# A change to a kernel

A Trainium2 kernel in Tile for eight cores. Each change is traced through the code before it is run; then its result is given, and at the end why.

## The inputs

From the reference program:

~~~python
kernel_name = 'mk_flamingo_gated_d1_seqx_r4_cf50c5'
~~~

The reference program's inputs, by name, type and shape, before any split over the cores:

~~~text
x: bfloat16 [8, 256, 512]
ctx_2048: bfloat16 [8, 256, 512]
g_xattn: bfloat16 [1]
g_ffn: bfloat16 [1]
L0_xattn_Wq: bfloat16 [512, 512]
L0_xattn_Wk: bfloat16 [128, 512]
L0_xattn_Wv: bfloat16 [128, 512]
L0_xattn_Wfc: bfloat16 [512, 512]
L0_xattn_bfc: bfloat16 [512]
L0_ffn_router_weight: bfloat16 [8, 512]
L0_ffn_sh_gate: bfloat16 [2048, 512]
L0_ffn_sh_up: bfloat16 [2048, 512]
L0_ffn_sh_down: bfloat16 [512, 2048]
L0_ffn_r_gate: bfloat16 [256, 512]
L0_ffn_r_up: bfloat16 [256, 512]
L0_ffn_r_down: bfloat16 [512, 256]
~~~

## The kernel

This version passes the check below.

~~~python
from concourse import mybir
from concourse.masks import make_identity
from concourse.replica_groups import get_cc_xor_peer_info
BF = mybir.dt.bfloat16
F32 = mybir.dt.float32
I32 = mybir.dt.int32
AF = mybir.ActivationFunctionType
OP = mybir.AluOpType
AX = mybir.AxisListType
ALL = ("core_a", "core_b", "hbm")
SHIFT = 0.3
PAD = 12
S_LO, S_HI = 1e-30, 1e30
def input_shard_spec():
    return {
        "x": (ALL, None, None),
        "ctx_2048": (ALL, None, None),
        "L0_xattn_Wfc": (ALL, None),
        "L0_ffn_sh_gate": (ALL, None),
        "L0_ffn_sh_up": (ALL, None),
        "L0_ffn_sh_down": (None, ALL),
        "L0_ffn_r_gate": (ALL, None),
        "L0_ffn_r_up": (ALL, None),
        "L0_ffn_r_down": (ALL, None),
    }
def kernel(tc, ins, outs):
    nc = tc.nc
    out = outs[0]
    from contextlib import ExitStack
    PE, ACT, DVE, POOL = mybir.EngineType.PE, mybir.EngineType.Activation, mybir.EngineType.DVE, mybir.EngineType.Pool
    with ExitStack() as ctx:
        cst = ctx.enter_context(tc.sbuf_pool(name="cst", bufs=1))
        wk = ctx.enter_context(tc.sbuf_pool(name="wk", bufs=2))
        ps = ctx.enter_context(tc.psum_pool(name="ps", bufs=1))
        def T(shape, dt, name):
            return cst.tile(shape, dt, name=name)
        def bank(tag, shape, dt=F32, bufs=1):
            return ps.tile(list(shape), dt, name=tag, tag=tag, bufs=bufs)
        SC = lambda shape=(128, 2, 512), dt=F32: bank("sc", shape, dt, bufs=2)
        GU = lambda shape=(128, 512), dt=F32: bank("gu", shape, dt, bufs=2)
        M = lambda shape=(128, 512), dt=F32: bank("m", shape, dt)
        DN = lambda shape=(128, 512), dt=F32: bank("dn", shape, dt)
        cs = lambda c: slice(c * 128, (c + 1) * 128)
        ctx.enter_context(tc.manual_schedule(engines={PE, ACT, DVE, POOL}))
        x_sb = T([128, 2, 512], BF, "x_sb")
        ctx_sb = T([128, 2, 512], BF, "ctx_sb")
        wk_sb = T([128, 512], BF, "wk_sb")
        wv_sb = T([128, 512], BF, "wv_sb")
        wq_sb = T([128, 4, 512], BF, "wq_sb")
        fc_sb = T([64, 512], BF, "fc_sb")
        g_sb = T([128, 2, 512], BF, "g_sb")
        u_sb = T([128, 2, 512], BF, "u_sb")
        d_sb = T([128, 4, 256], BF, "d_sb")
        rg_sb = T([32, 512], BF, "rg_sb")
        ru_sb = T([32, 512], BF, "ru_sb")
        rd_sb = T([64, 256], BF, "rd_sb")
        rt_sb = T([8, 512], BF, "rt_sb")
        bfc_sb = T([128, 512], BF, "bfc_sb")
        gx_sb = T([128, 2], BF, "gx_sb")
        xv = ins["x"][0].rearrange("(t p) d -> p t d", p=128)
        wqv = ins["L0_xattn_Wq"].rearrange("(b p) d -> p b d", p=128)
        gv = ins["L0_ffn_sh_gate"].rearrange("(b p) d -> p b d", p=128)
        uv = ins["L0_ffn_sh_up"].rearrange("(b p) d -> p b d", p=128)
        sp, aq = nc.sync.dma_start, nc.scalar.dma_start
        sp(out=x_sb[:, 0], in_=xv[:, 0])
        aq(out=wq_sb[:, 0:2], in_=wqv[:, 0:2])
        sp(out=wk_sb[:], in_=ins["L0_xattn_Wk"][:, :])
        aq(out=ctx_sb[:], in_=ins["ctx_2048"][0].rearrange("(t p) d -> p t d", p=128))
        sp(out=x_sb[:, 1], in_=xv[:, 1])
        sp(out=fc_sb[:], in_=ins["L0_xattn_Wfc"][:, :])
        sp(out=rg_sb[:], in_=ins["L0_ffn_r_gate"][:, :])
        sp(out=ru_sb[:], in_=ins["L0_ffn_r_up"][:, :])
        sp(out=g_sb[:, 0], in_=gv[:, 0])
        sp(out=u_sb[:, 0], in_=uv[:, 0])
        sp(out=wq_sb[:, 2:4], in_=wqv[:, 2:4])
        sp(out=wv_sb[:], in_=ins["L0_xattn_Wv"][:, :])
        sp(out=gx_sb[:, 0:1], in_=ins["g_xattn"][:].partition_broadcast(128))
        sp(out=gx_sb[:, 1:2], in_=ins["g_ffn"][:].partition_broadcast(128))
        sp(out=g_sb[:, 1], in_=gv[:, 1])
        sp(out=u_sb[:, 1], in_=uv[:, 1])
        sp(out=d_sb[:], in_=ins["L0_ffn_sh_down"].rearrange("(b p) d -> p b d", p=128))
        sp(out=rd_sb[:], in_=ins["L0_ffn_r_down"][:, :])
        sp(out=rt_sb[:], in_=ins["L0_ffn_router_weight"][:, :])
        sp(out=bfc_sb[:], in_=ins["L0_xattn_bfc"][:].partition_broadcast(128))
        wz = T([128, 512], BF, "wz")
        nc.vector.memset(wz[:].bitcast(F32), 0.0)
        mhalf = T([128, 1], F32, "mhalf")
        nc.vector.memset(mhalf[:], -0.5)
        warm = T([128, 1], F32, "warm")
        nc.scalar.activation(warm[:], mhalf[:], AF.Exp)
        ones = T([128, 128], BF, "ones")
        nc.gpsimd.memset(ones[:], 1.0)
        ident = T([128, 128], BF, "ident")
        make_identity(nc, ident[:])
        va = T([128, 2, 8, 17], BF, "va")
        nc.gpsimd.memset(va[:], 1.0)
        ak = T([128, 1], F32, "ak")
        nc.vector.tensor_reduce(ak[:], ident[:].rearrange("p (j e) -> p j e", e=32)[:, :, 0:16], axis=AX.XY, op=OP.add)
        lo = T([128, 1], F32, "lo")
        nc.vector.tensor_scalar(lo[:], ak[:], -1e38, None, op0=OP.mult)
        nk = T([128, 1], F32, "nk")
        nc.vector.tensor_scalar(nk[:], ak[:], 3 * SHIFT, -2 * SHIFT, op0=OP.mult, op1=OP.add)
        wqT = T([128, 4, 2, 4, 128], BF, "wqT")
        wkT = T([128, 4, 2, 128], BF, "wkT")
        wvT = T([128, 4, 128], BF, "wvT")
        V, A, G = nc.vector.tensor_copy, nc.scalar.copy, nc.gpsimd.tensor_copy
        def ln_stats(src, tagp):
            st = wk.tile([128, 6], F32, name=tagp + "st")
            nc.vector.bn_stats(st[:], src)
            mv = wk.tile([128, 2], F32, name=tagp + "mv")
            nc.vector.bn_aggr(mv[:], st[:])
            ve = wk.tile([128, 1], F32, name=tagp + "ve")
            nc.vector.tensor_scalar(ve[:], mv[:, 1:2], 1e-5, None, op0=OP.add)
            rs = wk.tile([128, 1], F32, name=tagp + "rs")
            nc.gpsimd.tensor_tensor(rs[:], ve[:], mhalf[:], op=OP.pow)
            return mv, rs
        def ln_apply(dst, src, mv, rs):
            nc.vector.tensor_scalar(dst, src, mv[:, 0:1], rs[:], op0=OP.subtract, op1=OP.mult)
        ctxT = T([128, 4, 256], BF, "ctxT")
        xn = T([128, 2, 512], BF, "xn")
        xnT = T([128, 2, 4, 128], BF, "xnT")
        kT = T([128, 2, 256], BF, "kT")
        qT = T([128, 2, 2, 512], BF, "qT")
        def wq_T(b, pt):
            for c in range(4):
                nc.tensor.transpose(pt[:, c, :], wq_sb[:, b, cs(c)], ident[:])
        def wq_cp(b, pt, cp):
            for jj in range(2):
                g = 2 * b + jj
                s, j = g // 4, g % 4
                cp(wqT[:, :, s, :, 32 * j:32 * j + 32].rearrange("p c h (r d) -> p c h r d", d=16),
                   pt[:, :, 64 * jj:64 * jj + 64].rearrange("p c (h o d) -> p c h o d", o=1, d=16).broadcast_to([128, 4, 4, 2, 16]))
        def T4(pt, src, cols=4):
            for c in range(cols):
                nc.tensor.transpose(pt[:, c, :], src[:, cs(c)], ident[:])
        def q_mm(s, t, pq, hhs=range(4)):
            for hh in hhs:
                for c in range(4):
                    nc.tensor.matmul(pq[:, cs(hh)], wqT[:, c, s, hh, :], xnT[:, t, c, :], start=(c == 0), stop=(c == 3))
        def q_cp(s, t, pq, c=slice(0, 512)):
            nc.vector.tensor_scalar(qT[:, s, t, c], pq[:, c], 0.25, lo[:], op0=OP.mult, op1=OP.max)
        def k_mm(s, pk):
            for c in range(4):
                nc.tensor.matmul(pk[:], wkT[:, c, s, :], ctxT[:, c, :], start=(c == 0), stop=(c == 3))
        def k_cp(s, pk, act):
            km = wk.tile([128, 1], F32, name="km")
            nc.vector.tensor_reduce(km[:], pk[:], axis=AX.X, op=OP.max, apply_absolute_value=True)
            kb = wk.tile([128, 1], F32, name="kb")
            nc.vector.tensor_tensor(kb[:], km[:], nk[:], op=OP.mult)
            if act:
                nc.scalar.activation(kT[:, s, :], pk[:], AF.Identity, bias=kb[:], scale=ak[:])
            else:
                nc.vector.tensor_scalar(kT[:, s, :], pk[:], ak[:], kb[:], op0=OP.mult, op1=OP.add)
        def heat(tile_, n):
            for _ in range(n):
                nc.tensor.matmul(tile_, ones[:], wz[:, 0:tile_.shape[-1]], start=True, stop=True)
        P = [T([128, 2, 4, 4, 128], BF, f"P{s}") for s in range(2)]
        at = [T([128, 512], BF, f"at{t}") for t in range(2)]
        aT = [T([128, 4, 128], BF, f"aT{t}") for t in range(2)]
        den = T([128, 4, 16], F32, "den")
        def p2_tile(t, s, k, mT=None, hot=0):
            kt, jp = k // 2, k % 2
            sc = SC()
            heat(sc[:, 0, :], hot)
            for i in range(2):
                j = 2 * jp + i
                r = slice(32 * j, 32 * j + 32)
                nc.tensor.matmul(sc[:, i, :], kT[r, s, cs(kt)], qT[r, s, t, :], start=True, stop=(mT is None))
                if mT is not None:
                    nc.tensor.matmul(sc[:, i, :], ones[r, :], mT[r], start=False, stop=True)
            nc.scalar.activation(P[s][:, kt, 2 * jp:2 * jp + 2].rearrange("p j h q -> p (j h q)"),
                                 sc[:].rearrange("p i n -> p (i n)"), AF.Exp)
        def av(t, s, pool=None):
            po = (pool or M)([128, 16, 17])
            for j in range(4):
                for hh in range(4):
                    for kt in range(2):
                        nc.tensor.matmul(po[:, 4 * j + hh, :], P[s][:, kt, j, hh, :], va[:, kt, 4 * s + j, :],
                                         start=(kt == 0), stop=(kt == 1))
            rc = den[:, 2 * t + s, :].rearrange("p (h o) -> p h o", o=1)
            nc.vector.reciprocal(rc, po[:, :, 16:17])
            nc.vector.tensor_tensor(at[t][:, s * 256:(s + 1) * 256].rearrange("p (h d) -> p h d", d=16),
                                    po[:, :, 0:16], rc.broadcast_to([128, 16, 16]), op=OP.mult)
        def at_T(t, s, pool, cp):
            pa = pool([128, 2, 128], BF)
            T4(pa, at[t][:, s * 256:(s + 1) * 256], 2)
            cp(aT[t][:, 2 * s:2 * s + 2, :], pa[:])
        pA = T([128, 512], BF, "pA")
        pB = T([128, 1024], BF, "pB")
        pC = T([128, 1024], BF, "pC")
        pD = T([128, 1152], BF, "pD")
        aA = T([128, 8, 512], BF, "aA")
        aB = T([128, 8, 1024], BF, "aB")
        aC = T([128, 8, 1024], BF, "aC")
        aD = T([128, 8, 1152], BF, "aD")
        rtT = T([128, 4, 8], BF, "rtT")
        def tr(groups, cps, pool=None):
            pt = (pool or GU)([128, sum(n * len(srcs) for _, srcs, n in groups)], BF)
            o = 0
            for _, srcs, n in groups:
                for sap in srcs:
                    nc.tensor.transpose(pt[:, o:o + n], sap, ident[0:n, 0:n])
                    o += n
            o = 0
            for (dst, srcs, n), cp in zip(groups, cps):
                if cp is not None:
                    cp(dst, pt[:, o:o + n * len(srcs)])
                o += n * len(srcs)
        def send(a, p):
            with tc.collective(replica_groups=[list(range(8))], shared_outs=[a[:]], sems=1) as cc:
                inc = cc.remote_dma_broadcast_einops(a[:], p[:], remote_sem=cc.sems[0], repeat="R p f -> S p R f")
                cc.wait_inc(cc.sems[0], inc, acquire=[a[:]])
        C4 = lambda t_: [t_[:, cs(c)] for c in range(4)]
        cv = lambda a, o, c, n: a[:, :, o:o + c * n].rearrange("p r (c n) -> p r c n", c=c)
        fcw = cv(aA, 0, 4, 64)
        rgw, ruw = cv(aA, 256, 4, 32), cv(aA, 384, 4, 32)
        gw = [cv(aB, 0, 4, 128), cv(aC, 0, 4, 128)]
        uw = [cv(aB, 512, 4, 128), cv(aC, 512, 4, 128)]
        dw = aD[:, :, 0:1024]
        rdw = cv(aD, 1024, 2, 64)
        rgp = T([128, 2, 4, 128], BF, "rgp")
        rup = T([128, 2, 4, 128], BF, "rup")
        x1 = T([128, 2, 512], F32, "x1")
        xn2T = T([128, 2, 4, 128], BF, "xn2T")
        tg = T([128, 2], F32, "tg")
        tgh = T([128, 1], F32, "tgh")
        bt = T([128, 512], F32, "bt")
        xb = T([128, 2, 512], F32, "xb")
        def fc_mm(t, s, pf):
            for c in (2 * s, 2 * s + 1):
                nc.tensor.matmul(pf[:], aT[t][:, c, :], fcw[:, :, c, :], start=(c == 0), stop=(c == 3))
        def chain1(t, pf):
            nc.vector.scalar_tensor_tensor(x1[:, t, :], pf[:].rearrange("p r n -> p (r n)"), tg[:, 0:1], xb[:, t, :], op0=OP.mult, op1=OP.add)
            return ln_stats(x1[:, t, :], "l2")
        def chain2(t, ln):
            xn2 = wk.tile([128, 512], BF, name="xn2")
            ln_apply(xn2[:], x1[:, t, :], *ln)
            return xn2
        def chain3(t, xn2, pool):
            pa = pool([128, 4, 128], BF)
            T4(pa, xn2)
            V(xn2T[:, t], pa[:])
        ys = [T([128, 8, 512], BF, f"ys{t}") for t in range(2)]
        yh = [T([128, 8, 256], BF, f"yh{i}") for i in range(2)]
        hs = [[T([128, 2, 128], BF, f"h{t}{k}") for k in range(9)] for t in range(2)]
        cw = [T([128, 1], F32, f"cw{t}") for t in range(2)]
        rhs = lambda t, c: xn2T[:, t, c, :]
        def router(t):
            pl = M([128, 8])
            for c in range(4):
                nc.tensor.matmul(pl[:], rhs(t, c), rtT[:, c, :], start=(c == 0), stop=(c == 3))
            top = wk.tile([128, 8], F32, name="top")
            nc.vector.max(top[:], pl[:])
            nt = wk.tile([128, 1], F32, name="nt")
            nc.vector.tensor_scalar(nt[:], top[:, 0:1], -1.0, None, op0=OP.mult)
            e2 = wk.tile([128, 2], F32, name="e2")
            sm = wk.tile([128, 1], F32, name="sm")
            nc.scalar.activation(e2[:], top[:, 0:2], AF.Exp, bias=nt[:], accum_out=sm[:])
            def rest():
                rs = wk.tile([128, 1], F32, name="rsm")
                nc.vector.reciprocal(rs[:], sm[:])
                w2 = wk.tile([128, 2], F32, name="w2")
                nc.vector.tensor_scalar(w2[:], e2[:], rs[:], None, op0=OP.mult)
                nc.vector.tensor_reduce(cw[t][:], w2[:], axis=AX.X, op=OP.add)
                nc.vector.tensor_tensor(cw[t][:], cw[t][:], tgh[:], op=OP.mult)
            return rest
        def gu(t, k, pg):
            if k == 0:
                ws = [lambda c, w=w, q=q: w[:, q, c, :] for w in (rgp, rup) for q in range(2)]
            else:
                b, rp = (k - 1) // 4, (k - 1) % 4
                ws = [lambda c, w=w[b], r=2 * rp + i: w[:, r, c, :] for w in (gw, uw) for i in range(2)]
            for n, w in enumerate(ws):
                for c in range(4):
                    nc.tensor.matmul(pg[:, n, :], w(c), rhs(t, c), start=(c == 0), stop=(c == 3))
            th = wk.tile([128, 2, 128], F32, name="th", bufs=3)
            nc.scalar.activation(th[:], pg[:, 0:2, :], AF.Tanh, scale=0.5)
            return th, pg
        def gu2(t, k, st):
            th, pg = st
            a = wk.tile([128, 2, 128], F32, name="sa", bufs=3)
            nc.vector.scalar_tensor_tensor(a[:], th[:], 1.0, pg[:, 0:2, :], op0=OP.add, op1=OP.mult)
            nc.vector.tensor_tensor(hs[t][k][:], a[:], pg[:, 2:4, :], op=OP.mult)
        x1r = [T([128, 512], F32, f"x1r{t}") for t in range(2)]
        def dn_r(t, pd):
            for q in range(2):
                nc.tensor.matmul(pd[:], hs[t][0][:, q, :], rdw[:, :, q, :], start=(q == 0), stop=(q == 1))
            nc.vector.scalar_tensor_tensor(x1r[t][:], pd[:].rearrange("p r n -> p (r n)"), cw[t][:], x1[:, t, :], op0=OP.mult, op1=OP.add)
        def dn_s(t, k, pd):
            b, rp = (k - 1) // 4, (k - 1) % 4
            for i in range(2):
                nc.tensor.matmul(pd[:], hs[t][k][:, i, :], dw[:, 2 * rp + i, b * 512:(b + 1) * 512],
                                 start=(k == 1 and i == 0), stop=(k == 8 and i == 1))
        def dn_h(k, i2, pd):
            b, rp = (k - 1) // 4, (k - 1) % 4
            for i in range(2):
                o = b * 512 + i2 * 256
                nc.tensor.matmul(pd[:], hs[1][k][:, i, :], dw[:, 2 * rp + i, o:o + 256],
                                 start=(k == 1 and i == 0), stop=(k == 8 and i == 1))
        def end_h(pds):
            ysrc = []
            for i, pd in enumerate(pds):
                y = T([128, 256], BF, f"yo{i}")
                nc.vector.scalar_tensor_tensor(y[:], pd[:], tgh[:], x1r[1][:, i * 256:(i + 1) * 256], op0=OP.mult, op1=OP.add)
                ysrc.append(y)
            with tc.collective(replica_groups=[list(range(8))], shared_outs=[yh[0][:], yh[1][:]], sems=2) as cc:
                for arm in tc.SwitchCoreId([POOL], n=128):
                    rank = arm.logical % 8
                    peer = get_cc_xor_peer_info(arm.logical, rank, node_id_4=arm.node_id_4)
                    for i in range(2):
                        cc.remote_dma(yh[i][:, rank, :], ysrc[i][:], remote_sem=cc.sems[i], pid=peer.peer_pid,
                                      routing_id=peer.peer_routing_id, dma_engine_mask=peer.peer_dma_mask)
                    if rank == 0:
                        for i in range(2):
                            n = sum(bin(get_cc_xor_peer_info(arm.logical + r, r, node_id_4=arm.node_id_4).peer_dma_mask).count("1")
                                    for r in range(8))
                            cc.wait_inc(cc.sems[i], n, acquire=[yh[i][:]])
            for i in range(2):
                nc.sync.dma_start(out=out[:, 128:256, i * 256:(i + 1) * 256].rearrange("r p d -> p r d"), in_=yh[i][:])
        def end(t, pd):
            y = T([128, 512], BF, f"y{t}")
            nc.vector.scalar_tensor_tensor(y[:], pd[:], tgh[:], x1r[t][:], op0=OP.mult, op1=OP.add)
            send(ys[t], y)
            nc.sync.dma_start(out=out[:, t * 128:(t + 1) * 128, :].rearrange("r p d -> p r d"), in_=ys[t][:])
        G4 = (128, 4, 128)
        B4 = ([128, 4, 128], BF)
        hot = DN()
        heat(hot[:], 7)
        ln0 = ln_stats(x_sb[:, 0, :], "l1")
        q0, q1 = GU(*B4), GU(*B4)
        wq_T(0, q0)
        wq_T(1, q1)
        wq_cp(1, q1, A)
        ln_apply(xn[:, 0, :], x_sb[:, 0, :], *ln0)
        wq_cp(0, q0, V)
        pw = DN(*B4)
        T4(pw, wk_sb)
        px = M(*B4)
        T4(px, xn[:, 0, :])
        V(xnT[:, 0], px[:])
        def wk_cp(s):
            V(wkT[:, :, s, :].rearrange("p c (j r d) -> p c j r d", r=2, d=16),
              pw[:, :, 64 * s:64 * s + 64].rearrange("p c (j o d) -> p c j o d", o=1, d=16).broadcast_to([128, 4, 4, 2, 16]))
        wk_cp(0)
        pc = SC((128, 4, 256), BF)
        for c in range(4):
            for t in range(2):
                nc.tensor.transpose(pc[:, c, cs(t)], ctx_sb[:, t, cs(c)], ident[:])
        A(ctxT[:, 0:2], pc[:, 0:2])
        V(ctxT[:, 2:4], pc[:, 2:4])
        tr([(pA[:, 0:256], C4(fc_sb), 64), (pA[:, 256:512], C4(rg_sb) + C4(ru_sb), 32)], [A, A], SC)
        wk_cp(1)
        ln1 = ln_stats(x_sb[:, 1, :], "l1")
        send(aA, pA)
        pq = M()
        q_mm(0, 0, pq, (0, 1, 2))
        pk = DN((128, 256))
        k_mm(0, pk)
        q_mm(0, 0, pq, (3,))
        k_cp(0, pk, True)
        q_cp(0, 0, pq)
        ln_apply(xn[:, 1, :], x_sb[:, 1, :], *ln1)
        q2, q3 = GU(*B4), GU(*B4)
        wq_T(2, q2)
        wq_T(3, q3)
        wq_cp(2, q2, V)
        wq_cp(3, q3, V)
        nc.scalar.activation(tg[:], gx_sb[:], AF.Tanh)
        p2_tile(0, 0, 0, hot=1)
        p2_tile(0, 0, 1)
        pk = DN((128, 256))
        k_mm(1, pk)
        p2_tile(0, 0, 2)
        k_cp(1, pk, False)
        pt = GU(*B4)
        T4(pt, wv_sb)
        pq = M()
        q_mm(1, 0, pq)
        V(wvT[:], pt[:])
        q_cp(1, 0, pq)
        p2_tile(0, 0, 3)
        px = DN(*B4)
        T4(px, xn[:, 1, :])
        V(xnT[:, 1], px[:])
        tr([(pB[:], C4(g_sb[:, 0]) + C4(u_sb[:, 0]), 128)], [V])
        send(aB, pB)
        nc.gpsimd.tensor_scalar(tgh[:], tg[:, 1:2], 0.5, None, op0=OP.mult)
        nc.gpsimd.tensor_scalar(bt[:], bfc_sb[:], tg[:, 0:1], None, op0=OP.mult)
        nc.gpsimd.tensor_tensor(xb[:, 0, :], x_sb[:, 0, :], bt[:], op=OP.add)
        p2_tile(0, 1, 0)
        pv = GU([128, 2, 128])
        for kt in range(2):
            for c in range(4):
                nc.tensor.matmul(pv[:, kt, :], ctxT[:, c, cs(kt)], wvT[:, c, :], start=(c == 0), stop=(c == 3))
        V(va[:, :, :, 0:16], pv[:].rearrange("p k (g d) -> p k g d", d=16))
        p2_tile(0, 1, 1)
        pq = M()
        q_mm(0, 1, pq, (0, 1))
        p2_tile(0, 1, 2)
        q_mm(0, 1, pq, (2, 3))
        q_cp(0, 1, pq)
        p2_tile(0, 1, 3)
        av(0, 0, DN)
        tr([(pC[:], C4(g_sb[:, 1]) + C4(u_sb[:, 1]), 128)], [V])
        p2_tile(1, 0, 0)
        for q in range(2):
            nc.gpsimd.tensor_copy(rgp[:, q].rearrange("p c (r n) -> p r c n", r=4), rgw[:, 4 * q:4 * q + 4])
            nc.gpsimd.tensor_copy(rup[:, q].rearrange("p c (r n) -> p r c n", r=4), ruw[:, 4 * q:4 * q + 4])
        at_T(0, 0, GU, V)
        p2_tile(1, 0, 1)
        av(0, 1)
        pf0 = DN((128, 8, 64))
        fc_mm(0, 0, pf0)
        p2_tile(1, 0, 2)
        pq = M()
        q_mm(1, 1, pq, (0, 1))
        at_T(0, 1, GU, V)
        fc_mm(0, 1, pf0)
        q_cp(1, 1, pq, slice(0, 256))
        ln = chain1(0, pf0)
        q_mm(1, 1, pq, (2, 3))
        q_cp(1, 1, pq, slice(256, 512))
        send(aC, pC)
        nc.gpsimd.tensor_tensor(xb[:, 1, :], x_sb[:, 1, :], bt[:], op=OP.add)
        for y in yh:
            nc.gpsimd.memset(y[:].bitcast(F32), 0.0)
        p2_tile(1, 0, 3)
        xn2 = chain2(0, ln)
        ptd = GU([128, 1024], BF)
        tr([(pD[:, 0:1024], [d_sb[:, o, cs(b)] for b in range(2) for o in range(4)], 128)], [None], lambda *a: ptd)
        pte = GU([128, 160], BF)
        tr([(pD[:, 1024:1152], [rd_sb[:, cs(c)] for c in range(2)], 64), (rtT[:].rearrange("p c n -> p (c n)"), C4(rt_sb), 8)], [None, None], lambda *a: pte)
        p2_tile(1, 1, 0, hot=4)
        chain3(0, xn2, DN)
        V(pD[:, 0:1024], ptd[:])
        V(pD[:, 1024:1152], pte[:, 0:128])
        V(rtT[:].rearrange("p c n -> p (c n)"), pte[:, 128:160])
        send(aD, pD)
        av(1, 0)
        p2_tile(1, 1, 1)
        at_T(1, 0, M, V)
        p2_tile(1, 1, 2)
        s0 = gu(0, 1, GU(G4))
        p2_tile(1, 1, 3)
        s1 = gu(0, 2, GU(G4))
        gu2(0, 1, s0)
        pf1 = DN((128, 8, 64))
        fc_mm(1, 0, pf1)
        gu2(0, 2, s1)
        av(1, 1)
        s0 = gu(0, 3, GU(G4))
        at_T(1, 1, M, A)
        s1 = gu(0, 4, GU(G4))
        gu2(0, 3, s0)
        fc_mm(1, 1, pf1)
        s0 = gu(0, 0, SC(G4))
        ln = chain1(1, pf1)
        gu2(0, 4, s1)
        mm = T([128, 2], F32, "mm")
        nc.vector.tensor_reduce(mm[:, 0:1], den[:], axis=AX.XY, op=OP.max)
        nc.vector.tensor_reduce(mm[:, 1:2], den[:], axis=AX.XY, op=OP.min)
        b0 = T([128, 1], F32, "b0")
        nc.vector.tensor_scalar(b0[:], mm[:, 0:1], 1.0 / S_LO, None, op0=OP.is_gt)
        bad = T([128, 1], BF, "bad")
        nc.vector.scalar_tensor_tensor(bad[:], mm[:, 1:2], 1.0 / S_HI, b0[:], op0=OP.is_lt, op1=OP.add)
        s1 = gu(0, 5, SC(G4))
        xn2 = chain2(1, ln)
        gu2(0, 0, s0)
        pb = M([1, 1])
        nc.tensor.matmul(pb[:], bad[:], ones[:, 0:1], start=True, stop=True)
        flag = T([1, 1], I32, "flag")
        V(flag[:], pb[:])
        s0 = gu(0, 6, GU(G4))
        chain3(1, xn2, M)
        gu2(0, 5, s1)
        s1 = gu(0, 7, SC(G4))
        gu2(0, 6, s0)
        fv = nc.values_load(flag[0:1, 0:1], min_val=0, max_val=256)
        s0 = gu(0, 8, GU(G4))
        rest0 = router(0)
        gu2(0, 7, s1)
        s1 = gu(1, 1, SC(G4))
        rest0()
        gu2(0, 8, s0)
        s0 = gu(1, 2, GU(G4))
        gu2(1, 1, s1)
        dn_r(0, SC((128, 8, 64)))
        gu2(1, 2, s0)
        pd0 = DN()
        for k in range(1, 9):
            dn_s(0, k, pd0)
        with tc.If(fv > 0):
            Mp = T([128, 4, 128], BF, "Mp")
            nc.vector.memset(Mp[:].bitcast(F32), 0.0)
            mTs = T([128, 4, 128], BF, "mTs")
            for t in range(2):
                for s in range(2):
                    for j in range(4):
                        r = slice(32 * j, 32 * j + 32)
                        sc = SC((128, 4, 256))
                        for hh in range(4):
                            nc.tensor.matmul(sc[:, hh, :], qT[r, s, t, cs(hh)], kT[r, s, :], start=True, stop=True)
                        mx = wk.tile([128, 4], F32, name="mx")
                        nc.vector.tensor_reduce(mx[:], sc[:], axis=AX.X, op=OP.max, negate=True)
                        V(Mp[:, :, 32 * j], mx[:])
                        nc.vector.tensor_tensor(Mp[:, :, 32 * j + 1], mx[:], Mp[:, :, 32 * j], op=OP.subtract)
                    pm = M([128, 4, 128], BF)
                    for hh in range(4):
                        nc.tensor.transpose(pm[:, hh, :], Mp[:, hh, :], ident[:])
                    V(mTs[:], pm[:])
                    for k in range(4):
                        p2_tile(t, s, k, mTs)
                    av(t, s)
                    at_T(t, s, GU, V)
                pf = GU((128, 8, 64))
                fc_mm(t, 0, pf)
                fc_mm(t, 1, pf)
                chain3(t, chain2(t, chain1(t, pf)), M)
            router(0)()
            for k in range(9):
                gu2(0, k, gu(0, k, GU(G4)))
            dn_r(0, GU((128, 8, 64)))
            for k in range(1, 9):
                dn_s(0, k, pd0)
            for k in (1, 2):
                gu2(1, k, gu(1, k, GU(G4)))
            heat(GU()[:], PAD)
        rest1 = router(1)
        s0 = gu(1, 3, SC(G4))
        end(0, pd0)
        rest1()
        s1 = gu(1, 0, GU(G4))
        gu2(1, 3, s0)
        s0 = gu(1, 4, SC(G4))
        gu2(1, 0, s1)
        pda = DN((128, 256))
        dn_h(1, 0, pda)
        s1 = gu(1, 5, GU(G4))
        gu2(1, 4, s0)
        dn_h(2, 0, pda)
        dn_r(1, M((128, 8, 64)))
        s0 = gu(1, 6, SC(G4))
        gu2(1, 5, s1)
        dn_h(3, 0, pda)
        s1 = gu(1, 7, GU(G4))
        gu2(1, 6, s0)
        dn_h(4, 0, pda)
        s0 = gu(1, 8, SC(G4))
        gu2(1, 7, s1)
        dn_h(5, 0, pda)
        pdb = M((128, 256))
        dn_h(1, 1, pdb)
        dn_h(6, 0, pda)
        gu2(1, 8, s0)
        dn_h(2, 1, pdb)
        dn_h(3, 1, pdb)
        dn_h(7, 0, pda)
        dn_h(8, 0, pda)
        for k in range(4, 9):
            dn_h(k, 1, pdb)
        end_h([pda, pdb])
~~~

## The check

Each version is built for the chip and then run in the instruction-level simulator with its race detector on. The run must end, and the outputs must be finite and agree with the reference within bounds. A version can fail by a data race, a semaphore race, a deadlock, NaN or inf, wrong values, a read of memory that it has not written, or a refusal by the build. The simulator fills memory that was never written with NaN and refuses most reads of bytes that still belong to an earlier tile. Tile gives a tile its slot at its first write; tiles of one tag take their slots in the order in which the code first writes them, while other ready work may be reordered; a deadlock over slots is found when the kernel is built.

## Change 1, to the kernel above

~~~diff
--- before.py
+++ after.py
@@ -107,6 +107,8 @@
         def ln_stats(src, tagp):
             st = wk.tile([128, 6], F32, name=tagp + "st")
             nc.vector.bn_stats(st[:], src)
+            return ln_rest(st, tagp)
+        def ln_rest(st, tagp):
             mv = wk.tile([128, 2], F32, name=tagp + "mv")
             nc.vector.bn_aggr(mv[:], st[:])
             ve = wk.tile([128, 1], F32, name=tagp + "ve")
@@ -236,10 +238,10 @@
             xn2 = wk.tile([128, 512], BF, name="xn2")
             ln_apply(xn2[:], x1[:, t, :], *ln)
             return xn2
-        def chain3(t, xn2, pool):
+        def chain3(t, xn2, pool, cp=V):
             pa = pool([128, 4, 128], BF)
             T4(pa, xn2)
-            V(xn2T[:, t], pa[:])
+            cp(xn2T[:, t], pa[:])
         ys = [T([128, 8, 512], BF, f"ys{t}") for t in range(2)]
         yh = [T([128, 8, 256], BF, f"yh{i}") for i in range(2)]
         hs = [[T([128, 2, 128], BF, f"h{t}{k}") for k in range(9)] for t in range(2)]
@@ -348,29 +350,30 @@
                 nc.tensor.transpose(pc[:, c, cs(t)], ctx_sb[:, t, cs(c)], ident[:])
         A(ctxT[:, 0:2], pc[:, 0:2])
         V(ctxT[:, 2:4], pc[:, 2:4])
-        tr([(pA[:, 0:256], C4(fc_sb), 64), (pA[:, 256:512], C4(rg_sb) + C4(ru_sb), 32)], [A, A], SC)
-        wk_cp(1)
-        ln1 = ln_stats(x_sb[:, 1, :], "l1")
-        send(aA, pA)
+        st1 = wk.tile([128, 6], F32, name="l1st")
+        nc.vector.bn_stats(st1[:], x_sb[:, 1, :])
         pq = M()
         q_mm(0, 0, pq, (0, 1, 2))
-        pk = DN((128, 256))
+        tr([(pA[:, 0:256], C4(fc_sb), 64), (pA[:, 256:512], C4(rg_sb) + C4(ru_sb), 32)], [A, A], SC)
+        pk = GU((128, 256))
         k_mm(0, pk)
         q_mm(0, 0, pq, (3,))
         k_cp(0, pk, True)
         q_cp(0, 0, pq)
-        ln_apply(xn[:, 1, :], x_sb[:, 1, :], *ln1)
+        wk_cp(1)
+        ln1 = ln_rest(st1, "l1")
+        send(aA, pA)
         q2, q3 = GU(*B4), GU(*B4)
         wq_T(2, q2)
         wq_T(3, q3)
         wq_cp(2, q2, V)
         wq_cp(3, q3, V)
         nc.scalar.activation(tg[:], gx_sb[:], AF.Tanh)
-        p2_tile(0, 0, 0, hot=1)
+        p2_tile(0, 0, 0, hot=3)
         p2_tile(0, 0, 1)
         pk = DN((128, 256))
         k_mm(1, pk)
-        p2_tile(0, 0, 2)
+        p2_tile(0, 0, 2, hot=2)
         k_cp(1, pk, False)
         pt = GU(*B4)
         T4(pt, wv_sb)
@@ -378,11 +381,12 @@
         q_mm(1, 0, pq)
         V(wvT[:], pt[:])
         q_cp(1, 0, pq)
+        ln_apply(xn[:, 1, :], x_sb[:, 1, :], *ln1)
         p2_tile(0, 0, 3)
+        tr([(pB[:], C4(g_sb[:, 0]) + C4(u_sb[:, 0]), 128)], [V])
         px = DN(*B4)
         T4(px, xn[:, 1, :])
         V(xnT[:, 1], px[:])
-        tr([(pB[:], C4(g_sb[:, 0]) + C4(u_sb[:, 0]), 128)], [V])
         send(aB, pB)
         nc.gpsimd.tensor_scalar(tgh[:], tg[:, 1:2], 0.5, None, op0=OP.mult)
         nc.gpsimd.tensor_scalar(bt[:], bfc_sb[:], tg[:, 0:1], None, op0=OP.mult)
@@ -401,25 +405,24 @@
         q_cp(0, 1, pq)
         p2_tile(0, 1, 3)
         av(0, 0, DN)
-        tr([(pC[:], C4(g_sb[:, 1]) + C4(u_sb[:, 1]), 128)], [V])
         p2_tile(1, 0, 0)
         for q in range(2):
             nc.gpsimd.tensor_copy(rgp[:, q].rearrange("p c (r n) -> p r c n", r=4), rgw[:, 4 * q:4 * q + 4])
             nc.gpsimd.tensor_copy(rup[:, q].rearrange("p c (r n) -> p r c n", r=4), ruw[:, 4 * q:4 * q + 4])
         at_T(0, 0, GU, V)
-        p2_tile(1, 0, 1)
         av(0, 1)
         pf0 = DN((128, 8, 64))
         fc_mm(0, 0, pf0)
+        p2_tile(1, 0, 1)
+        at_T(0, 1, GU, V)
         p2_tile(1, 0, 2)
+        fc_mm(0, 1, pf0)
+        ln = chain1(0, pf0)
         pq = M()
-        q_mm(1, 1, pq, (0, 1))
-        at_T(0, 1, GU, V)
-        fc_mm(0, 1, pf0)
-        q_cp(1, 1, pq, slice(0, 256))
-        ln = chain1(0, pf0)
-        q_mm(1, 1, pq, (2, 3))
-        q_cp(1, 1, pq, slice(256, 512))
+        q_mm(1, 1, pq)
+        q_cp(1, 1, pq)
+        pcc = GU([128, 1024], BF)
+        tr([(pC[:], C4(g_sb[:, 1]) + C4(u_sb[:, 1]), 128)], [A], lambda *a: pcc)
         send(aC, pC)
         nc.gpsimd.tensor_tensor(xb[:, 1, :], x_sb[:, 1, :], bt[:], op=OP.add)
         for y in yh:
@@ -466,12 +469,12 @@
         s1 = gu(0, 5, SC(G4))
         xn2 = chain2(1, ln)
         gu2(0, 0, s0)
+        s0 = gu(0, 6, GU(G4))
+        chain3(1, xn2, M, A)
         pb = M([1, 1])
         nc.tensor.matmul(pb[:], bad[:], ones[:, 0:1], start=True, stop=True)
         flag = T([1, 1], I32, "flag")
         V(flag[:], pb[:])
-        s0 = gu(0, 6, GU(G4))
-        chain3(1, xn2, M)
         gu2(0, 5, s1)
         s1 = gu(0, 7, SC(G4))
         gu2(0, 6, s0)
~~~

### Trace

1. The diff in order.
   - `ln_stats` is split: `bn_stats` into `st`, then `ln_rest(st, tagp)` (aggregate, add, gpsimd pow).
   - `chain3` gains `cp=V`, which writes `xn2T[:, t]`.
   - Prologue: `bn_stats` goes to a separate `st1` named `l1st`. The first three quarters of `q_mm(0,0)` move ahead of the `pA` transposes. The first `pk` goes from tag `dn` to `gu`. `wk_cp(1)`, the rest of ln1 and `send(aA, pA)` move after `q_cp(0,0)`. `hot` becomes 3 and 2 in two score tiles.
   - `ln_apply(xn[:, 1])` moves to after `q_cp(1,0)`. The `pB` transposes move ahead of the second `px`.
   - The `pC` transposes move late, into `pcc` (tag `gu`), and are copied by ACT. `p2_tile(1,0,1)`, `at_T(0,1)`, `fc_mm(0,1)` and `q_mm(1,1)` are reordered, and `q_cp(1,1)` is one call.
   - Tail: `gu(0,6)` and `chain3(1, xn2, M, A)` come before `pb`.

2. Names. `V, A, G = ...` stands above `ln_stats`, and `chain3` is defined after it, so the default `cp=V` resolves. `ln_rest` is a local function first called at ln0, after its definition. `st1` has shape [128, 6] as in `ln_stats`; `l1st` has two slots and two users. `ln1` is assigned before `ln_apply(xn[:, 1, :], ...)`. These close.

3. Does the first `q_mm(0,0)` read written weights? It reads `wqT[:, c, 0, hh, :]`. `wq_cp` with `g = 2*b+jj` and `s = g//4` gives s=0 for b=0 and b=1 only, and both copies precede. `xnT[:, 0]` is written by `V(xnT[:, 0], px[:])`, which also frees the only `m` bank for `pq`. The last quarter is issued after `k_mm(0)`, but each hh is a finished group with its own start and disjoint columns. The Trainium skill's PSUM page says a first matmul clears bits and leaves data, so finished quarters survive.

4. Is the single `dn` bank a trap, now that `pw` is read later? `hot` takes it first, then `pw`, written by `T4(pw, wk_sb)`. `wk_cp(0)` reads it early, `wk_cp(1)` after `q_cp(0,0)`. The next `dn` tile is the second `pk`, first written in `k_mm(1)` after `p2_tile(0,0,1)`. PE there waits for `wk_cp(1)` on DVE, which stands behind `k_cp(0)` and `q_cp(0,0)`; these need only earlier PE products. With the first `pk` left in `dn` there would have been a wait of `k_mm(0)` on `wk_cp(1)` and a cycle through `k_cp`; `pk = GU((128, 256))` avoids that. `k_mm(1)` reads `wkT[:, c, 1, :]`, written by `wk_cp(1)` earlier in the code, so the dependency exists.

5. `gu` slots in the prologue, two banks: `q0` slot 0, `q1` slot 1. `pk` takes one freed by the `wq_cp` of q0 or q1, `q2` the other, and `q3` waits for the release of `pk`. The last reader of `pk` is ACT's Identity in `k_cp(0, pk, True)`. ACT has before it `A(ctxT...)` and the two copies of `pA`, whose transposes PE issued before `k_mm(0)`. DVE supplies `kb` from `pk`. Nothing there needs q3, so `wq_T(3, q3)` proceeds. `wq_cp(2)` and `wq_cp(3)` follow in DVE order.

6. `sc` slots: `pc` in one, the `pA` tile in the other, then `p2_tile(0,0,0)` takes the slot of `pc`, released by `A(ctxT[:, 0:2]...)` and `V(ctxT[:, 2:4]...)`, both early. The tile for `p2_tile(0,0,1)` needs the ACT copies of `pA`, also early. With `hot=3` the extra matmuls write `sc[:, 0, :]` from `wz` with start and stop true; the score matmul for i=0 starts anew over the same 512 columns on the same engine. The skill's PSUM page has matmuls land in issue order, so no leftover reaches Exp.

7. POOL order around `send(aA)`. The pow inside `ln_rest` stands before the send, as do its inputs `ve` and `mhalf`. Hence `rs` for ln1 does not sit behind a wait for remote data. `pA` is written by ACT, independent of POOL. `aA` is first read by `rgw`/`ruw` copies and `fc_mm(0,0)`, both later, with `acquire=[a[:]]` on the wait.

8. Second half of the prologue. `ln_apply(xn[:, 1])` precedes `T4(px, xn[:, 1, :])`. The `pB` tile takes a `gu` slot left by q2 or q3 while `pt` holds one; V copies `pB` before `xnT[:, 1]`, matching the PE order. `px` in `dn` needs the second `pk` released by `k_cp(1, pk, False)`. `q_mm(0,1)` reads `xnT[:, 1]` after that copy. All ordered.

9. Middle stage. PE order: `p2_tile(1,0,0)`, transposes of at_T(0,0), `av(0,1)` into `m`, `fc_mm(0,0)` into `dn`, `p2_tile(1,0,1)`, at_T(0,1), `p2_tile(1,0,2)`, `fc_mm(0,1)`, `q_mm(1,1)`, `pC` transposes. `pf0` needs the release of `av(0,0, DN)` by its DVE multiply, which already precedes at_T(0,0). The `m` bank goes from `pq` of q_mm(0,1) to `po` of av(0,1) to `pq` of q_mm(1,1); the DVE multiply of av(0,1) stands before at_T(0,1)'s copy. Exp of `p2_tile(1,0,1)` overwrites part of `P[0]`, whose readers in `av(0,0)` are earlier. `qT[:, 0, 1]` comes from q_cp(0,1), earlier; `qT[:, 1, 1]` is first read in `p2_tile(1,1,0)`, after the single `q_cp(1,1)`.

10. Could `pcc` lock the `gu` banks against `ptd` and `pte`? Order of first writes: at_T(0,0), at_T(0,1), `pcc`, `ptd`, `pte`. `pcc` reuses the at_T(0,0) bank, `ptd` the at_T(0,1) bank after its V copy, `pte` the `pcc` bank after the ACT copy. That ACT copy is issued after Exp of `p2_tile(1,0,2)` and before Exp of `p2_tile(1,0,3)`; PE issued the `pC` transposes before either later tile. No loop. The tile is 8·128 = 1024 bf16, 2048 bytes, one bank. ACT may read PSUM in bf16 and write SBUF. `send(aC, pC)` follows the copy.

11. Tail. `gu(0,6)` takes the bank of gu(0,3), freed by `gu2(0,3)`. The `m` bank passes from at_T(1,1) (ACT copy) to `pa` of chain3, to `pb`, to the router. PE's `pb` matmul waits for ACT's copy of `pa`; ACT is behind the Tanh of gu(0,6), whose PE matmuls are already issued. `V(flag)` then precedes `gu2(0,5)`, while gu(0,7), needing the sc slot of gu(0,0), is freed by `gu2(0,0)`, earlier in DVE order. `th` has three slots; at most gu(0,5), gu(0,6) and one more are live, and gu(0,7)'s slot belonged to gu(0,0). `values_load` still follows `V(flag...)`. `xn2T[:, 1]` is written by ACT before gu(1,1) reads it.

12. Weighing. Every move keeps writer before reader in the code, and each single-bank tag drains on an instruction that needs no later tile. The riskiest new access is the late `wk_cp(1)` read of `pw`, closed by moving `pk` to `GU` and by the next `dn` write coming only at `k_mm(1)`. The arithmetic is unchanged apart from which engine copies bf16 data. The forecast is a pass.

Verdict before the run: it passes the check (chance of passing: 90 in 100).

### Result

The version passed the check.

## Why change 1 passed

A near version deadlocked:

~~~text
concourse.bass_interp.DeadlockException: Deadlock detected!
Tile dn_303 (needed by I-304, InstMatmult from kernel.py::146) is waiting for a slot of tag 'dn' (without tag= or offset=, a tile's tag is its name) of pool 'ps' (bufs=1); all of that tag's slots are held by dn_250.
If the tiles on a line above must be live at the same time, raise bufs= for their tag or give some of them another tag.
Core 0, ins I-305, InstMatmult from kernel.py::146 deadlocked waiting for instruction I-304, InstMatmult from kernel.py::146 to start in instruction I-305
[cut]
~~~

From that version to this one:

~~~diff
--- before.py
+++ after.py
@@ -356,5 +356,5 @@
         q_mm(0, 0, pq, (0, 1, 2))
         tr([(pA[:, 0:256], C4(fc_sb), 64), (pA[:, 256:512], C4(rg_sb) + C4(ru_sb), 32)], [A, A], SC)
-        pk = DN((128, 256))
+        pk = GU((128, 256))
         k_mm(0, pk)
         q_mm(0, 0, pq, (3,))
~~~

The easiest place to break was the single `dn` bank. The change moves `wk_cp(1)`, a reader of `pw` (tag `dn`, one slot), to after `q_cp(0, 0, pq)`. The first `pk` is written and read before that point.

In the near version this `pk` was `DN((128, 256))`. Its first write, in `k_mm(0, pk)`, needs the slot that `pw` keeps until `wk_cp(1)` has read it. On DVE, under `manual_schedule`, `wk_cp(1)` stands behind the work of `k_cp(0, pk, True)`, whose `tensor_reduce` reads the `pk` not yet written. The circle closes: matmul, slot, `wk_cp(1)`, `k_cp`, matmul.

The message fits. `dn_303`, needed by an InstMatmult, waits for tag `dn` with bufs=1, held by `dn_250`. Counted from the hunk headers, `kernel.py::146` is the matmul of `k_mm`, and the `dn` tile before the first `pk` is `pw`, so these are `pk` and `pw`. The only line that differs between the two versions is the one that picks the pool tag.

`pk = GU((128, 256))` takes one of two `gu` banks, freed by the `wq_cp` of `q0` or `q1`. The next `dn` tile is the `pk` of `k_mm(1, pk)`, by which time `wk_cp(1)` needs only finished work. That `dn` has one slot comes from the code's `bufs=1` and the message; that a slot is held until its tile's last access is done is how Tile releases slots.

On a chip. No chip run of this version is shown, and a pass in the simulator leaves that open.

The trace in hindsight. The forecast was right. Step 4 decided it: it named the cycle that `pk` in `dn` would form through `k_cp`, which the near version's run bears out. Step 5 closed the cost of the new tag: `q3` waits for `pk`, whose last reader on ACT needs nothing from `q3`.

Step 11 counts the `th` slots rightly. Tanh tiles run in the order 1, 2, 3, 4, 0, 5, 6, 7, so with three slots 7 reuses the slot of 0. At that point only 5, 6 and 7 are live.

The pass settles the doubts over `pcc`, the `m` bank and the later `wk_cp(1)` for the simulator only.

To carry over. When an engine-ordered kernel moves a read of a tile in a one-slot tag later, list the next tile of that tag and check that nothing ahead of the moved read on its engine needs that tile.
